# A change to a kernel

A Trainium2 kernel in raw Bass. Each change is traced through the code before it is run; then its result is given, and at the end why.

## The inputs

The reference program's inputs, by name, type and shape:

~~~text
x: float32 [8, 64, 512]
ctx_1024: float32 [8, 1601, 256]
L0_xattn_Wq: float32 [512, 2048]
L0_xattn_Wk: float32 [256, 2048]
L0_xattn_Wv: float32 [256, 2048]
L0_xattn_Wo: float32 [2048, 512]
L0_xattn_gq: float32 [128]
L0_xattn_gk: float32 [128]
L0_attn_w_attn: float32 [512, 1536]
L0_attn_b_attn: float32 [1536]
L0_attn_w_proj: float32 [512, 512]
L0_attn_b_proj: float32 [512]
L0_ffn_w_gate_up: float32 [4096, 512]
L0_ffn_w_proj: float32 [512, 2048]
~~~

## The kernel

This version passes the check below. Parts that the changes do not touch are left out, as marked.

~~~python
from contextlib import ExitStack
import concourse.bass as bass
import numpy as np
from concourse import mybir
F32 = mybir.dt.float32
F32R = mybir.dt.float32r
BF16 = mybir.dt.bfloat16
ALU = mybir.AluOpType
ACT = mybir.ActivationFunctionType
AX_X = mybir.AxisListType.X
P = 128
BANK = 512
# ... lines 13 to 23 left out
def products(pe, dst, l_hi, l_lo, r_hi, r_lo, first, last):
    pe.matmul(dst, l_hi, r_hi, start=first, stop=False)
    pe.matmul(dst, l_hi, r_lo, start=False, stop=False)
    return pe.matmul(dst, l_lo, r_hi, start=False, stop=last)
def low_part(dve, lo, src, hi):
    return dve.tensor_tensor(lo, src, hi.bitcast(F32), ALU.subtract)
def perceiver_block(nc, x, ctx, ctxT, wq, wk, wkT, wv, wo, gq, gk, w_attn, b_qk, b_v, w_proj, b_proj,
                    wguT, wpT, out):
    B, TQ, DM = x.shape
    TK, CD = ctx.shape[1], ctx.shape[2]
    HD = gq.shape[0]
    H = wq.shape[1] // HD
    NT = B * TQ
    MT = NT // P
    KD = DM // P
    KC = CD // P
    HQ = H * TQ
    GH = BANK // HD
    NG = H // GH
# ... lines 43 to 46 left out
    FT = FF // P
    NJ = FF // BANK
    NQK = 2 * DM // P
# ... lines 50 to 53 left out
    with ExitStack() as whole:
# ... lines 55 to 57 left out
        def bank(i, n=1):
            return ps[:, i * BANK:(i + n) * BANK]
# ... lines 60 to 76 left out
        wk_hi = keys.take("wk_hi", [P, KC, H * HD], F32R)
        wk_lo = keys.take("wk_lo", [P, KC, H * HD], F32R)
# ... lines 79 to 82 left out
        k_sum = keys.take("k_sum", [P, 2, H])
        k_mean = keys.take("k_mean", [P, 2, H])
        k_log = keys.take("k_log", [P, H])
        k_step = keys.take("k_step", [P, H])
        k_rstd = keys.take("k_rstd", [P, 2, H])
# ... lines 88 to 159 left out
        wa_hi = attn_weights.take("wa_hi", [P, 2, KD, BANK], F32R)
        wa_lo = attn_weights.take("wa_lo", [P, 2, KD, BANK], F32R)
# ... lines 162 to 166 left out
        qkT = work.take("qkT", [P, NQK, NT])
# ... lines 168 to 173 left out
        bias_qk = work.take("bias_qk", [P, NQK])
# ... lines 175 to 265 left out
        value_mm, oT_hi_done, oT_lo_done, wo_mm = (
            sem("value_mm"), sem("oT_hi_done"), sem("oT_lo_done"), sem("wo_mm"))
# ... lines 268 to 273 left out
        x1_done = sem("x1_done")
        qk_mm, qk_biased = sem("qk_mm"), sem("qk_biased")
        v_mm, v_biased = sem("v_mm"), sem("v_biased")
        causal_mm, causal_scaled, causal_max, causal_shift, causal_exped = (
            sem("causal_mm"), sem("causal_scaled"), sem("causal_max"), sem("causal_shift"), sem("causal_exped"))
        causal_sum, causal_rec, diag_top, diag_low = (
            sem("causal_sum"), sem("causal_rec"), sem("diag_top"), sem("diag_low"))
        pT_turned, pT_copied, attend_mm = sem("pT_turned"), sem("pT_copied"), sem("attend_mm")
        aT_hi_done, aT_lo_done, biased = sem("aT_hi_done"), sem("aT_lo_done"), sem("biased")
        proj_mm, x2_done = sem("proj_mm"), sem("x2_done")
        wide_dve, wide_act, wide_pool = sem("wide_dve"), sem("wide_act"), sem("wide_pool")
        gate_mm, up_mm, silu_done, h_done = sem("gate_mm"), sem("up_mm"), sem("silu_done"), sem("h_done")
        h_hi_done, h_lo_done, h_squared, h_sq_added = (
            sem("h_hi_done"), sem("h_lo_done"), sem("h_squared"), sem("h_sq_added"))
        down_mm, ssq_mm, h_var, h_rstd_done, y_done = (
            sem("down_mm"), sem("ssq_mm"), sem("h_var"), sem("h_rstd_done"), sem("y_done"))
        out_stored = [sem(f"out_stored{m}") for m in range(MT)]
        def max_count(s):
            return tiles[s][0] * (TT - 1) + max(tiles[s][1], 1)
        sum_count = max_count
        def evacuations(b, part=None):
            before = KC * min(b, B - 2) + NG * max(b - (B - 2), 0)
            if part is not None:
                return before + part + 1
            return before + (KC if b < B - 2 else NG)
        def fold_free(pe, j):
            if j >= 3:
                gc, h = divmod(j - 3, GH)
                if h == 0:
                    pe.wait_ge(fold_dve, gc + 1)
                else:
                    pe.wait_ge(fold_act, 3 * gc + h)
        WIDEN_EARLY = ("POOL", "ACT", "POOL", "POOL")
        WIDEN_LATE = ("DVE", "POOL", "ACT", "POOL")
        widen_order = [0, 1]
        for f in range(FT):
            j, fc = f // 4, f % 4
            if fc == 0:
                widen_order.append(3 * j + 2)
            elif fc < 3 and j + 1 < NJ:
                widen_order.append(3 * (j + 1) + fc - 1)
        def widen_done(pe, blk):
            i = widen_order.index(blk)
            late = max(i - 1, 0)
            pe.wait_ge(wide_act, i + 1)
            pe.wait_ge(wide_pool, 3 * min(i + 1, 2) + 2 * late)
            if late:
                pe.wait_ge(wide_dve, late)
        GATE_BANKS, UP_BANKS = (0, 6), (1, 7)
        Q_BANKS, T_BANKS, F_BANKS = (7, 0, 1), (2, 3), (4, 5, 6)
        NQT = NG * MT
        WK_STEPS = (1, 3, 5, 7, 8, 10, 11, 13)
        S_BANK, AV_BANK, LAST_AV_BANK, O_BANK = 2, 4, 0, 4
        SUM_BANKS = (2, 4)
# ... lines 328 to 334 stand in the diff
        def pe_program(pe):
            for m in range(MT):
                if m == 0:
                    pe.wait_ge(consts, 3)
                if m >= 2:
                    pe.wait_ge(ln_lo, m - 1)
                pe.wait_ge(ln_norm, m + 1)
                for k in range(KD):
                    t = pe.transpose(bank(m % 2)[:, k * P:(k + 1) * P], q_n[:, m % 2, k * P:(k + 1) * P], ident[:])
                t.then_inc(ln_turned, 1)
            folds = 0
            def fold(g, c):
                nonlocal folds
                if c == 0:
                    pe.wait_ge(qT_lo_done, MT * (g + 1))
                pe.wait_ge(wkT_lo_done, KC * g + c + 1)
                half = slice(c * P, (c + 1) * P)
                for h in range(GH):
                    fold_free(pe, folds)
                    products(pe, bank(F_BANKS[folds % 3]), wkT_hi[:, h, half], wkT_lo[:, h, half],
                             qT_hi[:, g % 2, h], qT_lo[:, g % 2, h], True, True).then_inc(fold_mm, 1)
                    folds += 1
            free = {0: (q_normed, 14), 1: (q_normed, 15)}
            def key_bank(s, g):
                kb, cols, i = g % 2, slice(g * BANK, (g + 1) * BANK), s % 4
                if g == 0:
                    pe.wait_ge(cT_lo_done, s + 1)
                if s == 0 and g == 0:
                    pe.wait_ge(wk_lo_done, KC * NG)
                pe.wait_ge(*free[kb])
                for k in range(KC):
                    done = products(pe, bank(kb), cT_hi[:, i, k], cT_lo[:, i, k],
                                    wk_hi[:, k, cols], wk_lo[:, k, cols], k == 0, k == KC - 1)
                done.then_inc(keys_mm, 1)
                free[kb] = (k_squared, NG * s + g + 1)
            for n in range(NQT + 3):
                g, m = divmod(n, MT)
                if n < NQT:
                    cols = slice(m * P, (m + 1) * P)
                    if g == 0:
                        pe.wait_ge(ln_lo, m + 1)
                    if n in (1, 2):
                        pe.wait_ge(ln_lo, n + 2)
                    if n >= 3:
                        pe.wait_ge(q_normed, n - 2)
                    for k in range(KD):
                        if m == 0:
                            pe.wait_ge(wq_lo_done, KD * g + k + 1)
                        done = products(pe, bank(Q_BANKS[n % 3]), xT_hi[:, k, cols], xT_lo[:, k, cols],
                                        wq_hi[:, g % 2, k], wq_lo[:, g % 2, k], k == 0, k == KD - 1)
                    done.then_inc(q_mm, 1)
                if n == NQT + 1:
                    key_bank(0, 0)
# ... lines 388 to 403 left out
            def scores(s, half):
# ... lines 405 to 413 left out
                for k in range(KC):
                    done = products(pe, bank(S_BANK + half), cT_hi[:, i, k], cT_lo[:, i, k],
                                    fq_hi[:, b % 2, k, hh], fq_lo[:, b % 2, k, hh], k == 0, k == KC - 1)
                if half == 1:
                    done.then_inc(scores_mm, 1)
            def weighted_context(v, c2):
# ... lines 420 to 425 left out
                elif t == 0 and b == B - 1 and c2 == 0:
                    pe.wait_ge(k_squared, NG * N)
                elif t == 0 and b == B - 1:
# ... lines 429 to 431 left out
                for half in range(2):
                    hh = slice(half * BANK, (half + 1) * BANK)
                    done = products(pe, bank(first + c2 * 2 + half), cn_hi[0:n, v % 2, cc], cn_lo[0:n, v % 2, cc],
                                    p_hi[0:n, v % 2, hh], p_lo[0:n, v % 2, hh], t == 0, t == TT - 1)
                done.then_inc(av_mm, 1)
            def denominators(b):
# ... lines 438 to 444 left out
                for half in range(2):
                    hh, dst = slice(half * BANK, (half + 1) * BANK), bank(SUM_BANKS[b - (B - 2)] + half)
                    pe.matmul(dst, ones[:], run_sum_hi[:, hh], start=True, stop=False)
                    done = pe.matmul(dst, ones[:], run_sum_lo[:, hh], start=False, stop=True)
                done.then_inc(sum_spread, 1)
            for s in range(N + LAG_AV):
                v = s - LAG_AV
                if s == N + 1:
                    denominators(B - 2)
                for g in range(NG):
                    if s < N and (s, g) != (0, 0):
                        key_bank(s, g)
                    if g < 2 and 1 < s <= N:
                        scores(s - 1, g)
                    if g == 3 and s in piece_at:
                        ternary_groups(s, piece_at[s])
                    if g >= 2 and v >= 0:
                        weighted_context(v, g - 2)
                    if g == 2 and v == N - 1:
                        denominators(B - 1)
                if s == 0:
                    for c in range(KC):
                        fold(NG - 1, c)
                if s == 1:
                    for half in range(2):
                        scores(0, half)
            for head in range(H + 1):
                if head < H:
                    i = head % NH3
                    pe.wait_ge(wv_lo_done, head + 1)
                    pe.wait_ge(pc_lo_done, KC * (head + 1))
                    if head < 2:
                        pe.wait_ge(evacuated, evacuations(B - 1))
                    else:
                        pe.wait_ge(oT_lo_done, head - 1)
                    for k in range(KC):
                        sums_hi, sums_lo = (pc[:, i, k].rearrange("p b q -> p (b q)") for pc in (pc_hi, pc_lo))
                        done = products(pe, bank(head % 2), wv_hi[:, i, k], wv_lo[:, i, k], sums_hi, sums_lo,
                                        k == 0, k == KC - 1)
                    done.then_inc(value_mm, 1)
                heads = [head - 1] if 1 <= head < H - 1 else [H - 2, H - 1] if head == H else []
                if heads:
                    pe.wait_ge(oT_lo_done, heads[-1] + 1)
                    pe.wait_ge(wo_lo_done, heads[-1] + 1)
                for m in range(MT if heads else 0):
                    cols = slice(m * P, (m + 1) * P)
                    for hd in heads:
                        done = products(pe, bank(O_BANK + m), oT_hi[:, hd % 2, cols], oT_lo[:, hd % 2, cols],
                                        wo_hi[:, hd % NH3], wo_lo[:, hd % NH3], hd == 0, hd == H - 1)
                    if head == H:
                        done.then_inc(o_done, 1)
                    elif m == MT - 1:
                        done.then_inc(wo_mm, 1)
            def y_turn(m):
                pe.wait_ge(ln_norm, MT + m + 1)
                if m >= 2:
                    pe.wait_ge(ln_lo, MT + m - 1)
                for k in range(KD):
# ... lines 503 to 535 stand in the diff
                    done = products(pe, bank(bk), yT_hi[:, k, cols], yT_lo[:, k, cols], wa_hi[:, 0, k], wa_lo[:, 0, k],
# ... lines 537 to 544 stand in the diff
                for j in range(HPB):
                    for r in range(4):
                        rows = slice(r * SD, (r + 1) * SD)
                        for half in range(2):
                            tk = slice(m * P + half * TQ, m * P + (half + 1) * TQ)
                            dst = ps[half * TQ:(half + 1) * TQ, r * BANK + j * TQ:r * BANK + (j + 1) * TQ]
                            done = pe.matmul(dst, qkT[rows, j, tk], qkT[rows, NQK // 2 + j, tk], start=True, stop=True)
                done.then_inc(causal_mm, 1)
            def attend(m):
                for step in range(5):
                    if step < 4:
                        g, tb = step, 4 + step % 2
                        if step == 0:
                            pe.wait_ge(diag_top, m + 1)
                            pe.wait_ge(diag_low, m + 1)
                        if m == 0 and step < 2:
                            pe.wait_ge(qk_biased, 2 * NQK)
                        else:
                            pe.wait_ge(pT_copied, 4 * m + step - 1)
                        for h in range(4):
                            t = pe.transpose(bank(tb)[:, h * P:(h + 1) * P], p_diag[:, m % 2, 4 * g + h, :], ident[:])
                        t.then_inc(pT_turned, 1)
                    if step >= 1:
                        g = step - 1
                        pe.wait_ge(pT_copied, 4 * m + g + 1)
                        if g == 0:
                            pe.wait_ge(v_biased, MT)
                            if m > 0:
                                pe.wait_ge(aT_lo_done, m)
                        for h in range(4):
                            head = 4 * g + h
                            done = pe.matmul(
                                ps[h * SD:(h + 1) * SD, 6 * BANK + g * P:6 * BANK + (g + 1) * P],
                                v_nat[:, m, head * SD:(head + 1) * SD], pT[:, g, h * P:(h + 1) * P],
                                start=True, stop=True)
                        done.then_inc(attend_mm, 1)
            def output(m):
                cols = slice(m * P, (m + 1) * P)
                pe.wait_ge(aT_lo_done, m + 1)
                if m == 0:
                    pe.wait_ge(wa_lo_done, 4 * KD)
                    pe.wait_ge(v_biased, MT)
                else:
                    pe.wait_ge(x2_done, m)
                for k in range(KD):
                    done = products(pe, bank(7), aT_hi[:, k, cols], aT_lo[:, k, cols], wa_hi[:, 1, k], wa_lo[:, 1, k],
                                    k == 0, k == KD - 1)
                done.then_inc(proj_mm, 1)
            def z_turn(m):
                pe.wait_ge(ln_norm, 2 * MT + m + 1)
                if m == 0:
                    pe.wait_ge(causal_scaled, 4 * MT)
                if m >= 2:
                    pe.wait_ge(ln_lo, 2 * MT + m - 1)
                for k in range(KD):
                    t = pe.transpose(bank(2 + m % 2)[:, k * P:(k + 1) * P], normed[:, m % 2, k * P:(k + 1) * P],
                                     ident[:])
                t.then_inc(ln_turned, 1)
            y_turn(0)
            y_turn(1)
            for j in range(NQK // 2):
                qk_chunk(0, j)
            y_turn(2)
# ... lines 608 to 624 stand in the diff
                if m >= 2:
                    z_turn(m - 2)
            output(MT - 1)
            def gate_or_up(f, up, m0, m1):
                bk, blk = (UP_BANKS if up else GATE_BANKS)[f % 2], 3 * (f // 4) + up
                ws, toks = slice(f % 4 * P, (f % 4 + 1) * P), slice(m0 * P, m1 * P)
                if f % 4 == 0:
                    widen_done(pe, blk)
                if f == 0 and m0 == 0:
                    if up:
                        pe.wait_ge(causal_scaled, 4 * MT)
                    pe.wait_ge(ln_lo, 2 * MT + 2)
                if f == 0 and m0 == 2:
                    pe.wait_ge(ln_lo, 2 * MT + MT)
                if f == 1:
                    if up:
                        pe.wait_ge(x2_done, MT)
                    else:
                        pe.wait_ge(aT_lo_done, MT)
                if f >= 2:
                    if up:
                        pe.wait_ge(h_done, f - 1)
                    else:
                        pe.wait_ge(silu_done, f - 1)
                for k in range(KD):
                    pe.matmul(bank(bk)[:, toks], wt[:, blk, k, ws], zT_hi[:, k, toks], start=k == 0, stop=False)
                    done = pe.matmul(bank(bk)[:, toks], wt[:, blk, k, ws], zT_lo[:, k, toks],
                                     start=False, stop=k == KD - 1)
                if m1 == MT:
                    done.then_inc(up_mm if up else gate_mm, 1)
            def down(f):
                pe.wait_ge(h_lo_done, f + 1)
                if f % 4 == 0:
                    widen_done(pe, 3 * (f // 4) + 2)
                for m in range(MT):
                    cols = slice(m * P, (m + 1) * P)
                    dst, w = bank(2 + m), wt[:, 3 * (f // 4) + 2, f % 4]
                    if f == 0:
                        if m < 2:
                            pe.wait_ge(ln_lo, 2 * MT + MT)
                        else:
                            pe.wait_ge(pT_copied, 4 * MT)
                    pe.matmul(dst, hT_hi[:, f % 2, cols], w, start=f == 0, stop=False)
                    done = pe.matmul(dst, hT_lo[:, f % 2, cols], w, start=False, stop=f == FT - 1)
                    if m == MT - 1 or f == FT - 1:
                        done.then_inc(down_mm, 1)
            gate_or_up(0, 0, 0, 2)
            z_turn(MT - 2)
            gate_or_up(0, 1, 0, 2)
            z_turn(MT - 1)
            for f in range(FT):
                gate_or_up(f, 0, 2 if f == 0 else 0, MT)
                gate_or_up(f, 1, 2 if f == 0 else 0, MT)
# ... lines 678 to 681 left out
            for m in range(MT):
                done = pe.matmul(bank(7)[:, m:m + 1], sq_sum[:, m * P:(m + 1) * P], ones_col[:], start=True, stop=True)
            done.then_inc(ssq_mm, 1)
            down(FT - 1)
        def dve_program(dve):
# ... lines 687 to 698 left out
            def low_turned(m, bk, hi, lo, r):
                cols = slice(m * P, (m + 1) * P)
                dve.wait_ge(ln_hi, r * MT + m + 1)
                low_part(dve, lo[:, :, cols], bank(bk).rearrange("p (k t) -> p k t", k=KD),
# ... lines 703 to 743 left out
            for n in range(NQT + 3):
# ... lines 745 to 778 left out
                if n in WK_STEPS:
                    low_wk(WK_STEPS.index(n))
# ... lines 781 to 813 left out
            def scale_scores(s):
# ... lines 815 to 820 left out
                dve.tensor_tensor(
                    ring_slot(s).rearrange("p (h q) -> p h q", h=H),
                    bank(S_BANK, 2)[0:n].rearrange("p (h q) -> p h q", h=H),
                    k_rstd[0:n, s % 2].unsqueeze(2).broadcast_to([n, H, TQ]), ALU.mult).then_inc(scaled, 1)
# ... lines 825 to 914 left out
            for s in range(N + LAG_AV):
# ... lines 916 to 938 left out
                if num:
                    track_sum(u)
                if scored:
                    scale_scores(s - 1)
                    track_max(s - 1)
                if s == N or v == N - 1:
                    sum_lo(tiles[max(v, 0)][0])
                if s + 2 < N and tiles[s][1] > 0:
                    low_cT(s + 2)
                if s < N and tiles[s][0] + 1 < B and tiles[s][1] in FQ_STEPS:
                    low_fq(tiles[s][0] + 1, FQ_STEPS.index(tiles[s][1]))
                if s in piece_at:
                    ternary_round(piece_at[s])
                if s + 2 < N and tiles[s][1] == 0:
                    low_cT(s + 2)
                if ends:
                    sum_refine(tiles[v][0])
                if s < N:
                    key_mean(s)
                if num:
                    low_cn(u)
                if s == N + 3:
                    for head in range(NH3):
                        low_head_weights(head)
            def low_pc(head):
                g, h, i = head // GH, head % GH, head % NH3
                qs = slice(h * TQ, (h + 1) * TQ)
                for k in range(KC):
                    dve.wait_ge(pc_hi_done, KC * head + k + 1)
                    low_part(dve, pc_lo[:, i, k], pc_raw[g % 2][:, :, k, qs], pc_hi[:, i, k]).then_inc(pc_lo_done, 1)
            def low_wa(n, k):
                i = [(0, 0), (1, 0), (0, 1), (1, 1), (0, 2), (1, 2), (0, 3), (1, 3)].index((n, k)) \
                    if n < 2 else n * KD + k
                dve.wait_ge(wa_hi_done, i + 1)
                low_part(dve, wa_lo[:, n % 2, k], wa_raw[n][:, k], wa_hi[:, n % 2, k]).then_inc(wa_lo_done, 1)
            evacuate(B - 1)
            low_pc(0)
            low_pc(1)
            for head in range(H):
                dve.wait_ge(oT_hi_done, head + 1)
                low_part(dve, oT_lo[:, head % 2], bank(head % 2), oT_hi[:, head % 2]).then_inc(oT_lo_done, 1)
                if head + 2 < H:
                    if head + 2 >= NH3:
                        low_head_weights(head + 2)
                    low_pc(head + 2)
                if head >= 3 * GH:
                    for n in range(2):
                        low_wa(n, head - 3 * GH)
            def add_value_output(m):
                dve.wait_ge(o_done, m + 1)
                dve.tensor_tensor(resid[:, m, :], resid[:, m, :], bank(O_BANK + m), ALU.add).then_inc(x1_done, 1)
                stats(m, (x1_done, m + 1), 1)
            def y_normalise(m):
# ... lines 992 to 1006 stand in the diff
                    dve.wait_ge(bias_in[1], 16)
                dve.tensor_tensor(v_nat[:, m], bank(6 + m % 2), bias_v[:], ALU.add).then_inc(v_biased, 1)
            def causal_shifted(m):
                i = m % 2
                dve.wait_ge(causal_mm, m + 1)
                if m == 0:
                    dve.wait_ge(mask_done, 1)
                if m >= 2:
                    dve.wait_ge(diag_top, m - 1)
                    dve.wait_ge(diag_low, m - 1)
                for r in range(4):
                    dve.scalar_tensor_tensor(
                        out=sc[:, i].rearrange("p (j r) k -> p r j k", r=4)[:, r],
                        in0=bank(r)[:, 0:HPB * TQ].rearrange("p (j k) -> p j k", j=HPB),
                        scalar=float(SD) ** -0.5,
                        in1=mask[:].unsqueeze(1).broadcast_to([P, HPB, TQ]),
                        op0=ALU.mult, op1=ALU.add).then_inc(causal_scaled, 1)
                dve.wait_ge(causal_scaled, 4 * (m + 1))
                dve.tensor_reduce(row_max[:, i], sc[:, i], AX_X, ALU.max).then_inc(causal_max, 1)
                dve.wait_ge(causal_max, m + 1)
                dve.tensor_tensor(sc[:, i], sc[:, i], row_max[:, i].unsqueeze(2).broadcast_to([P, SH, TQ]),
                                  ALU.subtract).then_inc(causal_shift, 1)
            def causal_probs(m):
                i, hp = m % 2, slice(0, TQ)
                dve.wait_ge(causal_exped, m + 1)
                dve.tensor_reduce(row_scale[:, i], sc[:, i], AX_X, ALU.add).then_inc(causal_sum, 1)
                dve.wait_ge(causal_sum, m + 1)
                dve.reciprocal(row_scale[:, i], row_scale[:, i]).then_inc(causal_rec, 1)
                dve.wait_ge(causal_rec, m + 1)
                if m == 0:
                    dve.wait_ge(consts, 12)
                if m >= 2:
                    dve.wait_ge(pT_turned, 4 * (m - 1))
                dve.tensor_tensor(p_diag[hp, i, :, hp], sc[hp, i], row_scale[hp, i].unsqueeze(2).broadcast_to(
                    [TQ, SH, TQ]), ALU.mult).then_inc(diag_top, 1)
            def output(m):
                dve.wait_ge(proj_mm, m + 1)
                dve.wait_ge(biased, m + 1)
                dve.tensor_tensor(resid[:, m, :], resid[:, m, :], bank(7), ALU.add).then_inc(x2_done, 1)
                stats(m, (x2_done, m + 1), 2)
            def z_normalise(m):
                if m >= 2:
                    dve.wait_ge(ln_turned, 2 * MT + m - 1)
                norm(m, normed[:, m % 2, :], 2)
            dve.wait_ge(consts, 14)
            dve.tensor_copy(mask[TQ:P], mask_b[TQ:P]).then_inc(mask_done, 1)
            add_value_output(0)
            add_value_output(1)
            y_normalise(0)
            y_normalise(1)
            add_value_output(2)
            low_turned(0, 2, yT_hi, yT_lo, 1)
            low_turned(1, 3, yT_hi, yT_lo, 1)
            add_value_output(3)
            y_normalise(2)
            y_normalise(3)
            for j in range(NQK // 2):
                qk_bias(0, j)
            low_turned(2, 2, yT_hi, yT_lo, 1)
# ... lines 1066 to 1089 stand in the diff
                         aT_hi[:, :, cols]).then_inc(aT_lo_done, 1)
                if m >= 2:
                    z_normalise(m - 2)
                if m >= 1:
                    output(m - 1)
                if m >= 3:
                    low_turned(m - 3, 2 + (m - 3) % 2, zT_hi, zT_lo, 2)
            z_normalise(MT - 2)
            low_turned(MT - 3, 2 + (MT - 3) % 2, zT_hi, zT_lo, 2)
            output(MT - 1)
            z_normalise(MT - 1)
            low_turned(MT - 2, 2 + (MT - 2) % 2, zT_hi, zT_lo, 2)
            low_turned(MT - 1, 2 + (MT - 1) % 2, zT_hi, zT_lo, 2)
            dve.wait_ge(proj_mm, MT)
            dve.wait_ge(attend_mm, 4 * MT)
            for f in range(FT):
                i = f % 2
                dve.wait_ge(silu_done, f + 1)
                dve.wait_ge(up_mm, f + 1)
                if f >= 2:
                    dve.wait_ge(h_squared, f - 1)
                dve.tensor_tensor(hT[:, i], silu[:, i], bank(UP_BANKS[i]), ALU.mult).then_inc(h_done, 1)
                dve.wait_ge(h_hi_done, f + 1)
                dve.wait_ge(h_done, f + 1)
                low_part(dve, hT_lo[:, i], hT[:, i], hT_hi[:, i]).then_inc(h_lo_done, 1)
                fc = f % 4
                blk = 3 * (f // 4) + 2 if fc == 0 else 3 * (f // 4 + 1) + fc - 1 if fc < 3 and f // 4 + 1 < NJ else None
                if blk is not None:
                    dve.tensor_copy(wt[:, blk, 0], w_bf[:, blk, 0]).then_inc(wide_dve, 1)
            dve.wait_ge(ssq_mm, 1)
            dve.tensor_scalar(h_rstd[:], bank(7)[:, 0:MT], 1.0 / FF, FFN_EPS, ALU.mult, ALU.add).then_inc(h_var, 1)
            dve.wait_ge(h_rstd_done, 1)
            for m in range(MT):
                dve.wait_ge(down_mm, FT - 1 + m + 1)
                dve.scalar_tensor_tensor(out=y_out[:, m], in0=bank(2 + m), scalar=h_rstd[:, m:m + 1],
                                         in1=resid[:, m, :], op0=ALU.mult, op1=ALU.add).then_inc(y_done, 1)
        def act_program(act):
            act.preload_act_table_set("natural_log_exp_and_others")
            def high_turned(m, bk, hi, r):
                act.wait_ge(ln_turned, r * MT + m + 1)
                act.copy(hi[:, :, m * P:(m + 1) * P], bank(bk).rearrange("p (k t) -> p k t", k=KD)).then_inc(ln_hi, 1)
            def high_wq(g, k):
                if k == 0:
                    act.wait_ge(wq_in[g % 2], 16 * (g // 2 + 1))
                    if g >= 2:
                        act.wait_ge(q_mm, MT * (g - 1))
                act.copy(wq_hi[:, g % 2, k], wq_raw[:, g % 2, k]).then_inc(wq_hi_done, 1)
            def high_wkT(g, c):
                half = slice(c * P, (c + 1) * P)
                if c == 0:
                    act.wait_ge(wkT_in[g % 2], 16 * (g // 2 + 1))
                if g > 0:
                    act.wait_ge(fold_mm, GH * (KC * (g - 1) + c + 1))
                act.copy(wkT_hi[:, :, half], wkT_raw[:, g % 2, :, half]).then_inc(wkT_hi_done, 1)
# ... lines 1144 to 1172 left out
            for n in range(NQT + 3):
# ... lines 1174 to 1198 left out
                if n in WK_STEPS:
                    high_wk(WK_STEPS.index(n))
# ... lines 1201 to 1220 left out
            def key_square(s, g):
# ... lines 1222 to 1230 left out
                for h in range(GH):
                    head = bank(g % 2)[0:n, h * HD:(h + 1) * HD]
                    done = act.activation(head, head, ACT.Square, accum_out=k_sum[0:n, i, g * GH + h:g * GH + h + 1])
                done.then_inc(k_squared, 1)
# ... lines 1235 to 1281 left out
            for s in range(N + LAG_AV):
# ... lines 1283 to 1306 left out
                if key and tiles[s][0] + 1 < B and tiles[s][1] in FQ_STEPS:
                    high_fq(tiles[s][0] + 1, FQ_STEPS.index(tiles[s][1]))
# ... lines 1309 to 1314 left out
                if key:
                    key_square(s, 3)
                if num:
                    high_cn(u)
                if s == 0:
                    for c in range(KC):
                        fold_copies(NG - 1, c)
                if key:
                    key_guess(s)
                if s == N + 2:
                    for head in range(NH3):
                        high_head_weights(head)
            def high_pc(head):
                g, h, i = head // GH, head % GH, head % NH3
                qs = slice(h * TQ, (h + 1) * TQ)
                if h == 0:
                    for c2 in range(KC):
                        act.wait_ge(pc_in[2 * (g % 2) + c2], 16 * (g // 2 + 1))
                if head in (0, GH):
                    act.wait_ge(evacuated, evacuations(B - 1, g))
                if head >= NH3:
                    act.wait_ge(value_mm, head - NH3 + 1)
                for k in range(KC):
                    act.copy(pc_hi[:, i, k], pc_raw[g % 2][:, :, k, qs]).then_inc(pc_hi_done, 1)
            def high_wa(n, k):
                if k == 0:
                    act.wait_ge(wa_in[n], 16)
                act.copy(wa_hi[:, n % 2, k], wa_raw[n][:, k]).then_inc(wa_hi_done, 1)
            sum_log(B - 1)
            sum_guess(B - 1)
            act.wait_ge(p_lo_done, N)
            high_pc(0)
            high_pc(1)
            for head in range(H):
                act.wait_ge(value_mm, head + 1)
                if head >= 2:
                    act.wait_ge(wo_mm, head - 1)
                act.copy(oT_hi[:, head % 2], bank(head % 2)).then_inc(oT_hi_done, 1)
                if head + 2 < H:
                    if head + 2 >= NH3:
                        high_head_weights(head + 2)
                    high_pc(head + 2)
                if head >= 3 * GH:
                    for n in range(2):
                        high_wa(n, head - 3 * GH)
            def causal_exp(m):
                act.wait_ge(causal_shift, m + 1)
                act.activation(sc[:, m % 2], sc[:, m % 2], ACT.Exp).then_inc(causal_exped, 1)
            def widen(blk, k):
                if blk == 0:
                    act.wait_ge(w_bf_in, 16)
                act.copy(wt[:, blk, k], w_bf[:, blk, k]).then_inc(wide_act, 1)
            for m in range(2):
# ... lines 1368 to 1389 stand in the diff
                act.copy(aT_hi[:, :, m * P:(m + 1) * P], bank(6).rearrange("p (k t) -> p k t", k=KD)).then_inc(
                    aT_hi_done, 1)
                if m >= 2:
                    if m == 2:
                        act.wait_ge(causal_mm, MT)
                    widen(m - 2, 1)
                if m >= 3:
                    act.wait_ge(v_mm, MT)
                    high_turned(m - 3, 2 + (m - 3) % 2, zT_hi, 2)
            high_turned(MT - 3, 2 + (MT - 3) % 2, zT_hi, 2)
            high_turned(MT - 2, 2 + (MT - 2) % 2, zT_hi, 2)
            high_turned(MT - 1, 2 + (MT - 1) % 2, zT_hi, 2)
            act.wait_ge(proj_mm, MT)
            act.wait_ge(attend_mm, 4 * MT)
            for f in range(FT):
                i, fc = f % 2, f % 4
                act.wait_ge(gate_mm, f + 1)
                if f >= 2:
                    act.wait_ge(h_done, f - 1)
                act.activation(silu[:, i], bank(GATE_BANKS[i]), ACT.Silu).then_inc(silu_done, 1)
                act.wait_ge(h_done, f + 1)
                if f >= 2:
                    act.wait_ge(down_mm, f - 1)
                act.copy(hT_hi[:, i], hT[:, i]).then_inc(h_hi_done, 1)
                if f >= 2:
                    act.wait_ge(h_sq_added, f - 1)
                act.activation(h_sq[:, i], hT[:, i], ACT.Square).then_inc(h_squared, 1)
                blk = 3 * (f // 4) + 2 if fc == 0 else 3 * (f // 4 + 1) + fc - 1 if fc < 3 and f // 4 + 1 < NJ else None
                if blk is not None:
                    widen(blk, 2)
        def pool_program(pool):
            pool.memset(ident[:], 0.0).then_inc(consts, 1)
            pool.memset(neg_half[:], -0.5).then_inc(consts, 1)
            pool.wait_ge(consts, 1)
            pool.affine_select(out=ident[:], in_=ident[:], compare_op=ALU.not_equal, fill=1.0, base=0,
                               pattern=[[-1, P]], channel_multiplier=1).then_inc(consts, 1)
            pool.memset(group_ones[:], 0.0).then_inc(consts, 1)
            pool.wait_ge(consts, 4)
            for g in range(P // GROUP):
                gs = slice(g * GROUP, (g + 1) * GROUP)
                pool.memset(group_ones[gs, gs], 1.0).then_inc(consts, 1)
            pool.wait_ge(consts, 6)
            pool.memset(ones_col[:], 1.0).then_inc(consts, 1)
            def inverse_root(m, r):
                pool.wait_ge(ln_stat, 3 * (r * MT + m + 1))
                pool.tensor_tensor(stat[:, m, 7:8], stat[:, m, 7:8], neg_half[:, 0:1], ALU.pow).then_inc(ln_rstd, 1)
            def keep_first(g, c):
                pool.wait_ge(fold_dve, KC * g + c + 1)
                pool.wait_ge(fold_act, 3 * (KC * g + c + 1))
                first = (fq_raw, run_max)[c]
                pool.tensor_scalar(
                    first[:, g * width:(g + 1) * width], folded[:, c, 0].rearrange("p h q -> p (h q)"), 1.0, 0.0,
                    ALU.mult, ALU.add).then_inc(fold_kept, 1)
# ... lines 1443 to 1537 left out
        def sp_program(sp):
# ... lines 1539 to 1602 left out
            def store_context(b):
# ... lines 1604 to 1607 left out
                elif b == B - 2:
# ... lines 1609 to 1655 left out
            for head in range(H):
# ... lines 1657 to 1668 left out
            sp.wait_ge(pc_lo_done, KC * H)
# ... lines 1670 to 1716 left out
~~~

## The check

Each version is built for the chip and then run in the instruction-level simulator with its race detector on. The run must end, and the outputs must be finite and agree with the reference within bounds. A version can fail by a data race, a semaphore race, a deadlock, NaN or inf, wrong values, a read of memory that it has not written, or a refusal by the build. The simulator fills memory that was never written with NaN and refuses most reads of bytes that still belong to an earlier tile.

## Change 1, to the kernel above

~~~diff
--- before.py
+++ after.py
@@ -328,7 +328,8 @@
         WHOLE = 2
         def spread_sum(b):
             return col_sum[:] if b < B - 2 else bank(SUM_BANKS[b - (B - 2)], 2)
-        QK_BANKS = (0, 1, 4, 5)
+        QK_BANKS = ((0, 1, 4, 5), (4, 5, 6, 7))
+        QK_CHUNKS = [(m0, j) for m0 in (0, 2) for j in range(NQK)]
         PW = BANK // P
         HPB = SH // 4
         width = GH * TQ
@@ -503,33 +504,31 @@
                     t = pe.transpose(bank(2 + m % 2)[:, k * P:(k + 1) * P], normed[:, m % 2, k * P:(k + 1) * P],
                                      ident[:])
                 t.then_inc(ln_turned, 1)
-            qk_count = 0
             def qk_chunk(m0, j):
-                nonlocal qk_count
-                n, jj = j // PW, j % PW
+                n, jj, i = j // PW, j % PW, QK_CHUNKS.index((m0, j))
                 ws, toks = slice(jj * P, (jj + 1) * P), slice(m0 * P, (m0 + 2) * P)
-                bk = QK_BANKS[qk_count % 4]
                 if j == 0:
                     pe.wait_ge(ln_lo, MT + m0 + 2)
                     pe.wait_ge(wa_lo_done, 2 * KD)
-                if qk_count < 2:
-                    pe.wait_ge(oT_lo_done, H - 1 + qk_count)
-                elif qk_count < 4:
-                    pe.wait_ge(x1_done, qk_count - 1)
+                if i < 2:
+                    pe.wait_ge(oT_lo_done, H - 1 + i)
+                elif i < 4:
+                    pe.wait_ge(x1_done, i - 1)
+                elif m0 == 2 and j in (2, 3):
+                    pe.wait_ge(x1_done, j + 1)
                 else:
-                    pe.wait_ge(qk_biased, qk_count - 3)
+                    pe.wait_ge(qk_biased, i - 3)
                 for k in range(KD):
-                    done = products(pe, bank(bk)[:, 0:2 * P], wa_hi[:, n, k, ws], wa_lo[:, n, k, ws],
+                    done = products(pe, bank(QK_BANKS[m0 // 2][j % 4])[:, 0:2 * P], wa_hi[:, n, k, ws], wa_lo[:, n, k, ws],
                                     yT_hi[:, k, toks], yT_lo[:, k, toks], k == 0, k == KD - 1)
                 done.then_inc(qk_mm, 1)
-                qk_count += 1
             def values(m):
                 bk = 6 + m % 2
                 cols = slice(m * P, (m + 1) * P)
                 if m == 0:
                     pe.wait_ge(wa_lo_done, 3 * KD)
                 if m < 2:
-                    pe.wait_ge(x1_done, m + 3)
+                    pe.wait_ge(qk_biased, 2 * NQK)
                 else:
                     pe.wait_ge(v_biased, m - 1)
                 for k in range(KD):
@@ -537,8 +536,8 @@
                                     k == 0, k == KD - 1)
                 done.then_inc(v_mm, 1)
             def causal_scores(m):
+                pe.wait_ge(qk_biased, NQK if m < 2 else 2 * NQK)
                 if m == 0:
-                    pe.wait_ge(qk_biased, 2 * NQK)
                     pe.wait_ge(ln_lo, MT + MT)
                 else:
                     pe.wait_ge(causal_scaled, 4 * m)
@@ -608,17 +607,19 @@
             y_turn(3)
             for j in range(NQK // 2, NQK):
                 qk_chunk(0, j)
-            for j in range(NQK):
+            causal_scores(0)
+            for j in range(NQK // 2):
+                qk_chunk(2, j)
+            causal_scores(1)
+            for j in range(NQK // 2, NQK):
                 qk_chunk(2, j)
             values(0)
+            causal_scores(2)
             values(1)
-            causal_scores(0)
             values(2)
+            causal_scores(3)
             values(3)
-            causal_scores(1)
             for m in range(MT):
-                if m + 2 < MT:
-                    causal_scores(m + 2)
                 attend(m)
                 if m >= 1:
                     output(m - 1)
@@ -992,15 +993,13 @@
                 if m >= 2:
                     dve.wait_ge(ln_turned, MT + m - 1)
                 norm(m, normed[:, m % 2, :], 1)
-            qk_count = 0
             def qk_bias(m0, j):
-                nonlocal qk_count
-                dve.wait_ge(qk_mm, qk_count + 1)
-                if qk_count == 0:
+                i = QK_CHUNKS.index((m0, j))
+                dve.wait_ge(qk_mm, i + 1)
+                if i == 0:
                     dve.wait_ge(bias_in[0], 16)
-                dve.tensor_scalar(qkT[:, j, m0 * P:(m0 + 2) * P], bank(QK_BANKS[qk_count % 4])[:, 0:2 * P],
+                dve.tensor_scalar(qkT[:, j, m0 * P:(m0 + 2) * P], bank(QK_BANKS[m0 // 2][j % 4])[:, 0:2 * P],
                                   bias_qk[:, j:j + 1], None, ALU.add).then_inc(qk_biased, 1)
-                qk_count += 1
             def value_bias(m):
                 dve.wait_ge(v_mm, m + 1)
                 if m == 0:
@@ -1066,24 +1065,29 @@
             low_turned(3, 3, yT_hi, yT_lo, 1)
             for j in range(NQK // 2, NQK):
                 qk_bias(0, j)
-            for j in range(NQK):
+            for j in range(NQK // 2):
                 qk_bias(2, j)
-                if j >= NQK // 2:
-                    low_wa(2, j - NQK // 2)
+                if j == 0:
+                    causal_shifted(0)
+            for j in range(NQK // 2, NQK):
+                qk_bias(2, j)
+                low_wa(2, j - NQK // 2)
+                if j == NQK // 2:
+                    causal_probs(0)
+                if j == NQK - 1:
+                    causal_shifted(1)
             value_bias(0)
+            causal_probs(1)
             value_bias(1)
-            causal_shifted(0)
             value_bias(2)
-            causal_probs(0)
-            value_bias(3)
-            causal_shifted(1)
             for k in range(KD):
                 low_wa(3, k)
+            value_bias(3)
+            causal_shifted(2)
+            causal_shifted(3)
             for m in range(MT):
-                if m + 1 < MT:
-                    causal_probs(m + 1)
                 if m + 2 < MT:
-                    causal_shifted(m + 2)
+                    causal_probs(m + 2)
                 dve.wait_ge(aT_hi_done, m + 1)
                 cols = slice(m * P, (m + 1) * P)
                 low_part(dve, aT_lo[:, :, cols], bank(6).rearrange("p (k t) -> p k t", k=KD),
@@ -1368,22 +1372,23 @@
                 high_turned(m, 2 + m % 2, yT_hi, 1)
             for m in range(2, MT):
                 high_turned(m, 2 + m % 2, yT_hi, 1)
+            causal_exp(0)
             act.wait_ge(qk_mm, 2 * NQK - NQK // 2)
             for k in range(KD):
                 high_wa(2, k)
-            causal_exp(0)
             causal_exp(1)
             act.wait_ge(qk_mm, 2 * NQK)
             for k in range(KD):
                 high_wa(3, k)
+            causal_exp(2)
             for m in range(MT):
                 for g in range(4):
                     act.wait_ge(pT_turned, 4 * m + g + 1)
                     if m > 0:
                         act.wait_ge(attend_mm, 4 * (m - 1) + g + 1)
                     act.copy(pT[:, g], bank(4 + g % 2)).then_inc(pT_copied, 1)
-                if m + 2 < MT:
-                    causal_exp(m + 2)
+                if m == 0:
+                    causal_exp(3)
                 if m + 2 == MT - 1:
                     act.activation(gk_col[:], gain[:], ACT.Silu)
                 act.wait_ge(attend_mm, 4 * (m + 1))
~~~

### Trace

**Step 1. The hunks in order.**
- `QK_BANKS` becomes two tuples, (0,1,4,5) for m0=0 and (4,5,6,7) for m0=2. `QK_CHUNKS` lists (m0, j) in order.
- `qk_chunk`: the counter becomes index `i`. Waits on `x1_done` are added for m0=2, j=2 and 3, and the bank comes from `QK_BANKS[m0 // 2][j % 4]`.
- `values`: m<2 now waits on `qk_biased` 2*NQK instead of `x1_done`.
- `causal_scores`: the `qk_biased` wait is NQK for m<2 and 2*NQK otherwise, on every call.
- PE order: `causal_scores(0..3)` is spread between the qk chunks and `values`, and leaves the attend loop.
- `qk_bias`: same index, same bank table.
- DVE order: `causal_shifted`, `causal_probs`, `value_bias` and `low_wa` are rearranged.
- ACT order: `causal_exp(0)` moves before `high_wa(2, k)`, `causal_exp(2)` before the attend loop, and `causal_exp(3)` into m=0.

**Step 2. Sizes.** `QK_CHUNKS` uses m0 in (0, 2) with two token tiles per chunk, and `bank(O_BANK + m)` with `O_BANK` = 4 fits m=0..3. So MT=4. `high_wa` is indexed by `head - 3 * GH`, and the eight (n, k) pairs give KD=4, hence DM=512 and NQK=8. `low_wa(2, j - NQK // 2)` for j=4..7 covers k=0..3, which agrees.

**Step 3. qk banks, m0=0.** i=0..7 use banks 0,1,4,5,0,1,4,5. i=0,1 wait on `oT_lo_done` H-1 and H; i=2,3 wait on `x1_done` 1 and 2, which free banks 4 and 5. i=4 waits on `qk_biased` 1, the reader of bank 0. i=7 waits on 4, the reader of bank 5. These match.

**Step 4. qk banks, m0=2.** i=8 writes bank 4, last used by i=6, so `qk_biased` 7 is needed, while `qk_biased, i - 3` asks only for 5. Is bank 4 overwritten too early? PE has already run `causal_scores(0)`, whose `pe.wait_ge(qk_biased, NQK if m < 2 else 2 * NQK)` demands 8. i=10 and i=11 take banks 6 and 7 after `x1_done` 3 and 4, which follow the reads in `add_value_output(2)` and `(3)`. i=12 reuses bank 4 and waits on 9, exactly the bias of i=8. i=15 waits on 12, the bias of i=11. The banks are ordered.

**Step 5. `causal_scores(0)`.** It writes banks 0 to 3. Banks 0 and 1 are free at `qk_biased` 8. Banks 2 and 3 held `y_turn(2)` and `y_turn(3)`, and `pe.wait_ge(ln_lo, MT + MT)` waits for their low parts. The operand `qkT[rows, j, tk]` for m=0 lies in tokens 0..127, written by the first eight biases. Each row group r writes its own bank r, so two row tiles never meet in one bank.

**Step 6. `causal_scores(1)`.** It waits on `causal_scaled` 4. DVE runs `qk_bias(2, 0)` and then `causal_shifted(0)`, whose `causal_mm` 1 was issued before chunk i=8. The four `.then_inc(causal_scaled, 1)` give 4. PE can continue.

**Step 7. wa slots.** ACT waits for `qk_mm` 12 before `high_wa(2, k)` writes `wa_hi[:, 0, k]`. Chunks with n=0 are j=0..3, the last being i=11, so count 12 covers them. ACT first runs `causal_exp(0)`, which needs `causal_shift` 1, already supplied before `qk_bias(2, 1)`. `high_wa(3, k)` waits on `qk_mm` 16, after all n=1 chunks. No slot is overwritten live.

**Step 8. DVE up to `value_bias(2)`.** After `qk_bias(2, 4)` and `low_wa(2, 0)`, `causal_probs(0)` needs `causal_exped` 1. After `qk_bias(2, 7)`, `causal_shifted(1)` needs `causal_mm` 2, issued by PE before i=12. `causal_scaled` stands at 8. `value_bias(0)` needs `v_mm` 1. `causal_probs(1)` needs `causal_exped` 2, given by ACT after `high_wa(2, k)`. `value_bias(1)` and `(2)` need `v_mm` 2 and 3.

**Step 9. PE over the same stretch.** `values(0)` waits on `wa_lo_done` 12 and `qk_biased` 16, both produced before `value_bias(0)`. `causal_scores(2)` waits on `causal_scaled` 8, available after `causal_shifted(1)`. `values(1)` needs only `qk_biased` 16. `values(2)` needs `v_biased` 1. So `v_mm` reaches 3.

**Step 10. The tail of that sequence.** Can `causal_scores(3)` start? PE order is `values(2)`, `causal_scores(3)`, `values(3)`. For m=3 the `else` branch is `pe.wait_ge(causal_scaled, 4 * m)`, which means 12. The only increments of `causal_scaled` are the four per call in `causal_shifted`; calls 0 and 1 make 8. The next four come from `causal_shifted(2)`.
On DVE the order is `value_bias(2)`, four `low_wa(3, k)`, `value_bias(3)`, `causal_shifted(2)`. `value_bias(3)` begins with `dve.wait_ge(v_mm, m + 1)`, value 4. The fourth `v_mm` comes from `values(3)`, which sits behind `causal_scores(3)` on PE. PE waits for DVE at 12 with 8 present; DVE waits for PE at 4 with 3 present.

**Step 11. Could something else break the cycle?** Both streams take waits in program order; the PE reorder window described in the Trainium skill's TensorE page pulls only LDWEIGHTS ahead, and MATMULs stay in order. `v_mm` is incremented only in `values`. ACT stops at `causal_exp(2)`, waiting on `causal_shift` 3, and supplies neither semaphore. The cycle is closed.

**Step 12. Remaining places.** `causal_shifted(2)` guards `sc[:, 0]` with `diag_top` 1 and `diag_low` 1. `causal_probs(2)` waits on `pT_turned` 4. Pool's side of `diag_low` is left out, so its order cannot be read. `attend(0)` waits on `qk_biased` 16 for banks 4 and 5 and on `v_biased` 4 for bank 6. None of these is reached after the stall.

**Step 13. Weighing.** No unordered access shows before the stall in the printed lines. The circular wait between `causal_scores(3)` and `value_bias(3)` does not depend on timing, so it should occur on every schedule. The forecast is a deadlock.

Verdict before the run: it deadlocks (chance of passing: 2 in 100).

### Result

The version deadlocked.

~~~text
DeadlockException: Deadlock detected!
simulate(): machine quiescent with 48 timeline(s) still parked — deadlock:
  core 0 I-12674: parked on SemWait { wait: SyncWait { sync_type: semaphore, id: 216, ant_name: Some("v_mm"), wait_mode: sem_ge_imm, wait_value: Some(4), wait_reg: None }, receive_overhead_ns: 7 }
  core 0 I-17368: parked on SemWait { wait: SyncWait { sync_type: semaphore, id: 221, ant_name: Some("causal_shift"), wait_mode: sem_ge_imm, wait_value: Some(3), wait_reg: None }, receive_overhead_ns: 8 }
  core 0 I-17731: parked on SemWait { wait: SyncWait { sync_type: semaphore, id: 224, ant_name: Some("causal_rec"), wait_mode: sem_ge_imm, wait_value: Some(3), wait_reg: None }, receive_overhead_ns: 8 }
  core 0 I-18551: parked on SemWait { wait: SyncWait { sync_type: semaphore, id: 250, ant_name: Some("y_done"), wait_mode: sem_ge_imm, wait_value: Some(1), wait_reg: None }, receive_overhead_ns: 0 }
[cut]
~~~

## Trying a fix

Step 10 found it: the line parked on `v_mm` 4 is `value_bias(3)`, and `causal_shift` 3 is ACT behind it; PE's `causal_scaled` 12 must lie in the cut. A repair must supply `causal_shifted(2)` before `value_bias(3)`; moving it on DVE keeps the new PE order.

~~~diff
--- before.py
+++ after.py
@@ -1083,6 +1083,6 @@
             for k in range(KD):
                 low_wa(3, k)
+            causal_shifted(2)
             value_bias(3)
-            causal_shifted(2)
             causal_shifted(3)
             for m in range(MT):
~~~

`causal_shifted(2)` needs `causal_mm` 3, issued before `values(2)`, and one count of each diagonal semaphore; it raises `causal_scaled` to 12, so PE reaches `values(3)` and `v_mm` 4. No count changes. `causal_shifted(3)` still follows the fourth scores. The risk is in the tail after the old stall, where Pool's left-out order of `diag_low` and widening could hide a second fault. The printed waits there hold, so a pass is likely. Chance of passing: 85 in 100.

The patched version passed the check.

The run confirms that the stall is gone and that nothing it hid fails the check, the left-out Pool order that the forecast doubted included; it was not run on a chip. The patch cures the fault and keeps PE's new order. It gives up only DVE's order: `value_bias(3)` now stands behind `causal_shifted(2)`. By the printed waits, issuing `values(3)` before `causal_scores(3)` on PE would also break the cycle, so the statement above that a repair must supply `causal_shifted(2)` before `value_bias(3)` is too strong; no run tested that other order.

## Why change 1 failed

The deciding rule is in the code: each program meets its waits in written order, and each of the two waits needs an increment behind the other.

The kernel before the change issued `causal_scores(2)` and `causal_scores(3)` only in the attend loop, after all of `values`, so `v_mm` 4 never depended on them.

A chip would be harmed too: the debugging page of the Trainium skill names unsatisfiable semaphore waits as a cause of hangs.

The trace in hindsight. Step 10 decided it, and the message bears out the `v_mm` side and step 11's reading of where ACT stops.

Step 12 left Pool's `diag_low` open, since those lines are left out. The message names no engine for the entry parked on `causal_rec` 3; that it is Pool at the lower-diagonal work of the third tile, past the first two, is likely, not printed. The bank reuse traced in steps 3 to 5 drew no complaint, and the patched version passed with it unchanged. The trace named no second fault, and the run showed none.

To carry over. When calls are interleaved anew on two engines, write both orders side by side and, for each counted wait, check that the call giving the last needed increment does not sit behind a wait on something the blocked engine has yet to issue.
